# A change to a kernel

A Trainium2 kernel in Tile for eight cores. Each change is traced through the code before it is run; then its result is given, and at the end why.

## The inputs

From the reference program:

~~~python
kernel_name = 'mk_decoder_preln_d1_seqx_r4_e54141'
~~~

The reference program's inputs, by name, type and shape, before any split over the cores:

~~~text
x: bfloat16 [2, 512, 1024]
ctx_4096: bfloat16 [2, 1024, 1024]
L0_attn_Wq: bfloat16 [1024, 1024]
L0_attn_Wk: bfloat16 [1024, 256]
L0_attn_Wv: bfloat16 [1024, 256]
L0_attn_Wo: bfloat16 [1024, 1024]
L0_xattn_x1_scale: bfloat16 [1]
L0_xattn_x1_zp: bfloat16 [1]
L0_xattn_x2_scale: bfloat16 [1]
L0_xattn_x2_zp: bfloat16 [1]
L0_ffn_weight: bfloat16 [1024, 1024]
L0_ffn_bias: bfloat16 [1024]
~~~

## The kernel

This version passes the check below.

~~~python
import numpy as np
import concourse.bass as bass
import concourse.tile as tile
from concourse import mybir
from concourse.libnrt import (
    PhysicalAddress,
    get_dma_mask_from_physical,
    logical_to_physical_core_id,
)
F32 = mybir.dt.float32
BF16 = mybir.dt.bfloat16
FP16 = mybir.dt.float16
I16 = mybir.dt.int16
U8 = mybir.dt.uint8
ALU = mybir.AluOpType
ACTF = mybir.ActivationFunctionType
AX = mybir.AxisListType
ENG = mybir.EngineType
T = 512
D = 1024
NT = 4
KT = 8
HD = 32
P = 128
EPS = 1e-5
CHUNKS = (256, 256, 256, 256)
PIECES = ((0, 0, 512), (1, 0, 256), (1, 256, 256))
SM_SCALE = 1.0 / float(np.sqrt(np.float32(HD)))
def input_shard_spec():
    return {
        "x": ("core_a", None, None),
        "ctx_4096": ("core_a", None, None),
        "L0_attn_Wq": (None, ("core_b", "hbm")),
        "L0_attn_Wk": (None, ("core_b", "hbm")),
        "L0_attn_Wv": (None, ("core_b", "hbm")),
        "L0_ffn_weight": (("core_a", "core_b", "hbm"), None),
    }
def _rope_tables():
    inv = 1.0 / 500000.0 ** (np.arange(0, HD, 2, dtype=np.float32) / np.float32(HD))
    f = np.einsum("i,j->ij", np.arange(T, dtype=np.float32), inv.astype(np.float32))
    cos, sin = np.cos(f), np.sin(f)
    tab = np.concatenate([cos, cos, -sin, sin], axis=1).astype(np.float32)
    return np.ascontiguousarray(tab.reshape(NT, P, 2 * HD).transpose(1, 0, 2))
class _Peer:
    def __init__(self, arm):
        self.rank = arm.logical % 8
        self.base = arm.logical - self.rank
        self.node = arm.node_id_4
        self.phys = arm.pa.phys
    def to(self, r):
        ph = logical_to_physical_core_id(self.base + r, self.node, trn_type="TRN2")
        pa = PhysicalAddress.from_phys(ph)
        return pa.rid, pa.pnc, get_dma_mask_from_physical(self.phys, ph)
def _take(mask, taken, n):
    out = 0
    for e in range(16):
        if n and (mask & ~taken) >> e & 1:
            out |= 1 << e
            n -= 1
    assert n == 0
    return out
def kernel(tc: tile.TileContext, ins: dict, outs: list) -> None:
    nc = tc.nc
    x_d, c_d = ins["x"][0], ins["ctx_4096"][0]
    wq_d, wk_d, wv_d, wo_d = (ins["L0_attn_W" + s] for s in "qkvo")
    wf_d, bias_d = ins["L0_ffn_weight"], ins["L0_ffn_bias"]
    out_d = outs[0][:, :, :].rearrange("b t d -> (b t) d")
    rope_d = nc.inline_tensor(_rope_tables(), name="rope_tab")
    ident_np = np.eye(P, dtype=np.float32)
    ident_d = nc.inline_tensor(ident_np, name="ident_tab")
    with (
        tc.tile_pool(name="per", bufs=1) as per,
        tc.tile_pool(name="wk", bufs=2) as wk,
        tc.tile_pool(name="ps", bufs=1, space=bass.MemoryType.PSUM) as ps,
    ):
        x_sb = per.tile([P, NT, D], BF16, name="x_sb")
        wqkv = per.tile([P, KT, 384], BF16, name="wqkv")
        wo = per.tile([P, KT, D], BF16, name="wo")
        craw = per.tile([P, KT, D], BF16, name="craw")
        cu8 = per.tile([P, KT, D], U8, name="cu8")
        cq = per.tile([P, KT, D], FP16, name="cq")
        wf = per.tile([P, D], BF16, name="wf")
        wfi = per.tile([P, D], I16, name="wfi")
        wfh = per.tile([P, D], FP16, name="wfh")
        wfT = per.tile([P, KT, P], FP16, name="wfT")
        wfA = per.tile([P, 8, KT, P], FP16, name="wfA")
        bias_b = per.tile([P, D], BF16, name="bias_b")
        bias_q = per.tile([P, D], I16, name="bias_q")
        xres = per.tile([P, D], BF16, name="xres")
        rope = per.tile([P, NT, 2 * HD], F32, name="rope")
        ident_b = per.tile([P, P], BF16, name="ident_b")
        ident_h = per.tile([P, P], FP16, name="ident_h")
        sc4 = per.tile([P, 4], BF16, name="sc4")
        sc = per.tile([P, 8], F32, name="sc")
        eps_t = per.tile([P, 1], F32, name="eps_t")
        cst = per.tile([P, 2], F32, name="cst")
        vaug = per.tile([P, NT, 2, HD + 1], BF16, name="vaug")
        qkT = per.tile([P, 4, NT, P], BF16, name="qkT")
        ctxS = per.tile([P, NT, 2, P], BF16, name="ctxS")
        ctxR = per.tile([P, 4, 2, P], BF16, name="ctxR")
        x1 = per.tile([P, D], F32, name="x1")
        x2 = per.tile([P, D], F32, name="x2")
        xh = per.tile([P, D], FP16, name="xh")
        qT = per.tile([P, KT, P], FP16, name="qT")
        gath = [per.tile([P, 8, n], BF16, name=f"gath{i}") for i, n in enumerate(CHUNKS)]
        dum = per.tile([P, T], BF16, name="dum")
        for t in range(NT):
            nc.sync.dma_start(out=x_sb[:, t, :], in_=x_d[t * P : (t + 1) * P, :])
        nc.scalar.dma_start(out=wqkv[:, :, 0:256], in_=wq_d[:, :].rearrange("(p k) n -> p k n", p=P))
        nc.scalar.dma_start(out=wqkv[:, :, 256:320], in_=wk_d[:, :].rearrange("(p k) n -> p k n", p=P))
        nc.scalar.dma_start(out=wqkv[:, :, 320:384], in_=wv_d[:, :].rearrange("(p k) n -> p k n", p=P))
        nc.gpsimd.dma_start(out=ident_b[:], in_=ident_d[:, :])
        nc.gpsimd.dma_start(out=ident_h[:], in_=ident_d[:, :])
        nc.sync.dma_start(out=rope[:], in_=rope_d[:, :, :])
        for i, nm in enumerate(("x1_scale", "x1_zp", "x2_scale", "x2_zp")):
            nc.sync.dma_start(
                out=sc4[:, i : i + 1], in_=ins["L0_xattn_" + nm][:].partition_broadcast(P)
            )
        nc.sync.dma_start(out=wf[:], in_=wf_d[:, :])
        for h in range(2):
            nc.sync.dma_start(
                out=craw[:, 4 * h : 4 * h + 4, :],
                in_=c_d.rearrange("(k p) n -> p k n", p=P)[:, 4 * h : 4 * h + 4, :],
            )
        nc.sync.dma_start(out=wo[:], in_=wo_d[:, :].rearrange("(k p) n -> p k n", p=P))
        pid = nc.sync.partition_id()
        nc.sync.dma_start(out=xres[:], in_=x_d[bass.ds((pid & 3) * P, P), :])
        nc.sync.dma_start(out=bias_b[:], in_=bias_d[:].partition_broadcast(P))
        nc.scalar.preload_act_table_set("natural_log_exp_and_others")
        nc.vector.memset(eps_t[:], EPS)
        nc.vector.memset(cst[:, 0:1], float(np.log(256.0)))
        nc.vector.memset(cst[:, 1:2], -127.5 / 256.0)
        nc.vector.memset(dum[:], 0.0)
        nc.vector.memset(vaug[:], 1.0)
        nc.vector.reciprocal(sc[:, 7:8], sc4[:, 0:1])
        nc.vector.reciprocal(sc[:, 2:3], sc4[:, 2:3])
        nc.vector.tensor_scalar(sc[:, 1:2], sc4[:, 1:2], 1024.0, None, ALU.add)
        nc.vector.tensor_copy(sc[:, 3:4], sc4[:, 3:4])
        nc.vector.tensor_tensor(sc[:, 4:5], sc4[:, 0:1], sc4[:, 2:3], ALU.mult)
        nc.vector.tensor_scalar(sc[:, 5:6], sc[:, 1:2], -1.0, None, ALU.mult)
        nc.vector.tensor_scalar(sc[:, 6:7], sc4[:, 3:4], -1.0, None, ALU.mult)
        nc.scalar.activation(sc[:, 0:1], sc[:, 7:8], ACTF.Ln)
        def ln_stats(srcs):
            st = wk.tile([P, len(srcs), 6], F32, name="bnst", bufs=4)
            for i, s in enumerate(srcs):
                nc.vector.bn_stats(st[:, i, :], s)
            mv = wk.tile([P, 2], F32, name="mv", bufs=4)
            nc.vector.bn_aggr(mv[:], st[:])
            rs = wk.tile([P, 1], F32, name="rs", bufs=4)
            nc.scalar.activation(rs[:], mv[:, 1:2], ACTF.Ln, bias=eps_t[:])
            nc.scalar.activation(rs[:], rs[:], ACTF.Exp, scale=-0.5)
            return mv, rs
        with tc.collective(
            replica_groups=[list(range(8))],
            shared_outs=[wfA[:], ctxR[:]] + [g[:] for g in gath],
            sems=6,
        ) as cc:
            s_wf, s_ctx = cc.sems[0], cc.sems[1]
            s_out = cc.sems[2:6]
            for t in range(NT):
                mv, rs = ln_stats([x_sb[:, t, 0:512], x_sb[:, t, 512:1024]])
                xn = wk.tile([P, D], BF16, name="xn")
                nc.vector.tensor_scalar(
                    xn[:], x_sb[:, t, :], mv[:, 0:1], rs[:], ALU.subtract, ALU.mult
                )
                tp = ps.tile([P, KT, P], BF16, name="tp", bufs=2)
                xnv = xn[:].rearrange("p (a k) -> p k a", k=KT)
                for k in range(KT):
                    nc.tensor.transpose(tp[:, k, :], xnv[:, k, :], ident_b[:])
                xT = wk.tile([P, KT, P], BF16, name="xT")
                nc.vector.tensor_copy(xT[:, 0:4, :], tp[:, 0:4, :])
                nc.scalar.copy(xT[:, 4:8, :], tp[:, 4:8, :])
                mm = ps.tile([P, 384], F32, name="mm", bufs=1)
                for k in range(KT):
                    nc.tensor.matmul(
                        mm[:], lhsT=xT[:, k, :], rhs=wqkv[:, k, :],
                        start=(k == 0), stop=(k == KT - 1),
                    )
                qk = wk.tile([P, 10, 2, 16], BF16, name="qk")
                nc.scalar.copy(qk[:].rearrange("p a b c -> p (a b c)"), mm[:, 0:320])
                nc.scalar.copy(
                    vaug[:, t, :, 0:HD], mm[:, 320:384].rearrange("p (g d) -> p g d", g=2)
                )
                cosb = rope[:, t, 0:HD].unsqueeze(1).to_broadcast([P, 10, HD])
                r1 = wk.tile([P, 10, HD], BF16, name="r1")
                r2 = wk.tile([P, 10, 2, 16], BF16, name="r2")
                nc.vector.tensor_tensor(
                    r1[:], qk[:].rearrange("p a b c -> p a (b c)"), cosb, ALU.mult
                )
                for hf in range(2):
                    sb = rope[:, t, HD + 16 * hf : HD + 16 * hf + 16].unsqueeze(1).to_broadcast([P, 10, 16])
                    nc.vector.tensor_tensor(r2[:, :, hf, :], qk[:, :, 1 - hf, :], sb, ALU.mult)
                qr = wk.tile([P, 4, P], BF16, name="qr")
                r2f = r2[:].rearrange("p a b c -> p a (b c)")
                nc.vector.tensor_tensor(
                    qr[:, 0:2, :].rearrange("p g (h d) -> p (g h) d", d=HD),
                    r1[:, 0:8, :], r2f[:, 0:8, :], ALU.add,
                )
                for g in range(2):
                    nc.vector.tensor_tensor(
                        qr[:, 2 + g, :].rearrange("p (h d) -> p h d", d=HD),
                        r1[:, 8 + g, :].unsqueeze(1).to_broadcast([P, 4, HD]),
                        r2f[:, 8 + g, :].unsqueeze(1).to_broadcast([P, 4, HD]),
                        ALU.add,
                    )
                tq = ps.tile([P, 4, P], BF16, name="tp", bufs=2)
                for i in range(4):
                    nc.tensor.transpose(tq[:, i, :], qr[:, i, :], ident_b[:])
                nc.vector.tensor_copy(qkT[:, :, t, :], tq[:])
                pv = ps.tile([P, 8, HD + 1], F32, name="pv", bufs=1)
                w = (t + 1) * P
                for g in range(2):
                    for hh in range(2):
                        s = ps.tile([P, 2, T], F32, name="s", bufs=2)
                        for i in range(t + 1):
                            for h2 in range(2):
                                r = 32 * (2 * hh + h2)
                                nc.tensor.matmul(
                                    s[:, h2, i * P : (i + 1) * P],
                                    lhsT=qkT[r : r + 32, 2 + g, i, :],
                                    rhs=qkT[r : r + 32, g, t, :],
                                    start=True, stop=True, tile_position=(r, 0),
                                )
                        pt = wk.tile([P, 2, T], BF16, name="pt", bufs=4)
                        nc.scalar.activation(pt[:, :, 0:w], s[:, :, 0:w], ACTF.Exp, scale=SM_SCALE)
                        nc.gpsimd.affine_select(
                            pt[:, :, t * P : w], pt[:, :, t * P : w],
                            pattern=[[0, 2], [1, P]], compare_op=ALU.is_ge, fill=0.0,
                            base=0, channel_multiplier=-1,
                        )
                        for h2 in range(2):
                            for i in range(t + 1):
                                nc.tensor.matmul(
                                    pv[:, 4 * g + 2 * hh + h2, :],
                                    lhsT=pt[:, h2, i * P : (i + 1) * P],
                                    rhs=vaug[:, i, g, :],
                                    start=(i == 0), stop=(i == t),
                                )
                rl = wk.tile([P, 8], F32, name="rl", bufs=4)
                nc.vector.reciprocal(rl[:].unsqueeze(2), pv[:, :, HD : HD + 1])
                cx = wk.tile([P, 2, P], BF16, name="cx")
                nc.vector.tensor_tensor(
                    cx[:].rearrange("p g (h d) -> p (g h) d", d=HD),
                    pv[:, :, 0:HD], rl[:].unsqueeze(2).to_broadcast([P, 8, HD]), ALU.mult,
                )
                tcx = ps.tile([P, 2, P], BF16, name="tp", bufs=2)
                for g in range(2):
                    nc.tensor.transpose(tcx[:, g, :], cx[:, g, :], ident_b[:])
                nc.vector.tensor_copy(ctxS[:, t, :, :], tcx[:])
            nc.gpsimd.tensor_scalar(wfi[:], wf[:], 256.0, 0.0, ALU.mult, ALU.add)
            nc.gpsimd.tensor_copy(wfh[:], wfi[:])
            tw = ps.tile([P, KT, P], FP16, name="tp", bufs=2)
            for k in range(KT):
                nc.tensor.transpose(tw[:, k, :], wfh[:, k * P : (k + 1) * P], ident_h[:])
            nc.vector.tensor_copy(wfT[:], tw[:])
            inc = cc.remote_dma_broadcast_einops(
                wfA[:].rearrange("p r k o -> p r (k o)"), wfT[:].rearrange("p k o -> p (k o)"),
                remote_sem=s_wf, repeat="R p f -> S p R f",
            )
            cc.wait_inc(s_wf, inc, acquire=[wfA[:]])
            for k in range(KT):
                nc.gpsimd.tensor_scalar(
                    cu8[:, k, :], craw[:, k, :], sc[:, 2:3], sc[:, 3:4], ALU.mult, ALU.add
                )
                nc.gpsimd.tensor_scalar(cq[:, k, :], cu8[:, k, :], 1.0, sc[:, 6:7], ALU.mult, ALU.add)
            nc.gpsimd.tensor_scalar(bias_q[:], bias_b[:], 256.0, 0.0, ALU.mult, ALU.add)
            for arm in tc.SwitchCoreId([ENG.Pool], n=256):
                me = _Peer(arm)
                half = me.rank - me.rank % 4
                taken, trs = 0, []
                for j in range(4):
                    rid, pnc, mask = me.to(half + j)
                    m = _take(mask, taken, 4)
                    taken |= m
                    trs.append(
                        bass.RemoteDMATransfer(
                            dma_engine_mask=m,
                            srcs=[ctxS[:, j, :, :].rearrange("p g q -> p (g q)")],
                            dsts=[
                                bass.Dst(
                                    ctxR[:, me.rank % 4, :, :].rearrange("p g q -> p (g q)"),
                                    rid=rid, pnc=pnc, write_sem=s_ctx.sem,
                                )
                            ],
                        )
                    )
                cc.remote_dma_fused(trs)
            cc.wait_inc(s_ctx, 16, acquire=[ctxR[:]])
            wtile = ps.tile([P, T], F32, name="mm", bufs=1)
            def warm(n):
                for _ in range(n):
                    nc.tensor.matmul(wtile[:], lhsT=dum[:, 0:P], rhs=dum[:], start=True, stop=True)
            def rstd(st, bias):
                mv = wk.tile([P, 2], F32, name="mv", bufs=4)
                nc.vector.bn_aggr(mv[:], st[:])
                rs = wk.tile([P, 1], F32, name="rs", bufs=4)
                nc.scalar.activation(rs[:], mv[:, 1:2], ACTF.Ln, bias=eps_t[:])
                nc.scalar.activation(rs[:], rs[:], ACTF.Exp, scale=-0.5, bias=bias)
                return mv, rs
            with tc.manual_schedule(engines={ENG.PE, ENG.Activation, ENG.DVE}):
                a = ps.tile([P, 2, T], F32, name="s", bufs=2)
                st = wk.tile([P, len(PIECES), 6], F32, name="bnst2", bufs=2)
                for i, (n, c0, w) in enumerate(PIECES):
                    nc.tensor.matmul(
                        a[:, n, c0 : c0 + w], lhsT=ident_b[:],
                        rhs=xres[:, n * T + c0 : n * T + c0 + w], start=True, stop=False,
                    )
                    for k in range(KT):
                        nc.tensor.matmul(
                            a[:, n, c0 : c0 + w], lhsT=ctxR[:, k // 2, k % 2, :],
                            rhs=wo[:, k, n * T + c0 : n * T + c0 + w],
                            start=False, stop=(k == KT - 1),
                        )
                    nc.vector.bn_stats(st[:, i, :], a[:, n, c0 : c0 + w])
                    nc.scalar.copy(x1[:, n * T + c0 : n * T + c0 + w], a[:, n, c0 : c0 + w])
                warm(8)
                mv, rs = rstd(st, sc[:, 0:1])
                nb = wk.tile([P, 1], F32, name="nb", bufs=2)
                nc.vector.tensor_scalar(nb[:], mv[:, 0:1], rs[:], sc[:, 1:2], ALU.mult, ALU.subtract)
                b = ps.tile([P, 2, T], F32, name="s", bufs=2)
                tq2 = ps.tile([P, KT, P], FP16, name="tp", bufs=2)
                kk = ((0, 1), (1, 2), (2, 4), (4, 6), (6, 8))
                for k0, k1 in kk:
                    cs = slice(k0 * P, k1 * P)
                    nc.vector.tensor_scalar(xh[:, cs], x1[:, cs], rs[:], nb[:], ALU.mult, ALU.subtract)
                    nc.vector.tensor_scalar(xh[:, cs], xh[:, cs], 1024.0, 1279.0, ALU.max, ALU.min)
                    for k in range(k0, k1):
                        nc.tensor.transpose(tq2[:, k, :], xh[:, k * P : (k + 1) * P], ident_h[:])
                    nc.scalar.activation(
                        qT[:, k0:k1, :], tq2[:, k0:k1, :], ACTF.Identity, bias=sc[:, 5:6]
                    )
                    for k in range(k0, k1):
                        nc.tensor.matmul(
                            b[:, 0, :], lhsT=qT[:, k, :], rhs=cq[:, k, 0:T],
                            start=(k == 0), stop=(k == KT - 1),
                        )
                st = wk.tile([P, len(PIECES), 6], F32, name="bnst2", bufs=2)
                for i, (n, c0, w) in enumerate(PIECES):
                    cs = slice(n * T + c0, n * T + c0 + w)
                    for k in range(KT):
                        if i:
                            nc.tensor.matmul(
                                b[:, n, c0 : c0 + w], lhsT=qT[:, k, :], rhs=cq[:, k, cs],
                                start=(k == 0), stop=(k == KT - 1),
                            )
                    nc.vector.scalar_tensor_tensor(
                        x2[:, cs], b[:, n, c0 : c0 + w], sc[:, 4:5], x1[:, cs], ALU.mult, ALU.add
                    )
                    nc.vector.bn_stats(st[:, i, :], x2[:, cs])
                warm(8)
                mv, rs = rstd(st, cst[:, 0:1])
                nb = wk.tile([P, 1], F32, name="nb", bufs=2)
                nc.vector.tensor_scalar(nb[:], mv[:, 0:1], rs[:], None, ALU.mult)
                xi = per.tile([P, D], I16, name="xi")
                xT3 = per.tile([P, KT, P], FP16, name="xT3")
                tq3 = ps.tile([P, KT, P], FP16, name="tp", bufs=2)
                f = ps.tile([P, 2, T], F32, name="s", bufs=2)
                def ffn(c, k):
                    o0 = sum(CHUNKS[:c])
                    nc.tensor.matmul(
                        f[:, o0 // T, o0 % T : o0 % T + CHUNKS[c]], lhsT=xT3[:, k, :],
                        rhs=wfA[:, o0 // P : (o0 + CHUNKS[c]) // P, k, :],
                        start=(k == 0), stop=(k == KT - 1),
                    )
                for k0, k1 in kk:
                    cs = slice(k0 * P, k1 * P)
                    nc.vector.tensor_scalar(xi[:, cs], x2[:, cs], rs[:], nb[:], ALU.mult, ALU.subtract)
                    nc.vector.tensor_copy(xh[:, cs], xi[:, cs])
                    for k in range(k0, k1):
                        nc.tensor.transpose(tq3[:, k, :], xh[:, k * P : (k + 1) * P], ident_h[:])
                    nc.scalar.copy(xT3[:, k0:k1, :], tq3[:, k0:k1, :])
                    for k in range(k0, k1):
                        ffn(0, k)
                for c, w in enumerate(CHUNKS):
                    o0 = sum(CHUNKS[:c])
                    cs = slice(o0, o0 + w)
                    if c:
                        for k in range(KT):
                            ffn(c, k)
                    o1 = wk.tile([P, w], I16, name=f"o1{w}")
                    nc.scalar.activation(
                        o1[:], f[:, o0 // T, o0 % T : o0 % T + w], ACTF.Identity,
                        bias=cst[:, 1:2], scale=1.0 / 256.0,
                    )
                    o2 = wk.tile([P, w], I16, name=f"o2{w}")
                    nc.vector.tensor_tensor(o2[:], o1[:], bias_q[:, cs], ALU.add)
                    nc.vector.scalar_tensor_tensor(
                        gath[c][:, 0, :], o2[:], 1.0 / 256.0, x2[:, cs], ALU.mult, ALU.add
                    )
            for c, w in enumerate(CHUNKS):
                o0 = sum(CHUNKS[:c])
                for arm in tc.SwitchCoreId([ENG.Pool, ENG.SP], n=256):
                    me = _Peer(arm)
                    if me.rank:
                        rid, pnc, mask = me.to(0)
                        cc.remote_dma(
                            gath[c][:, me.rank, :], gath[c][:, 0, :], remote_sem=s_out[c],
                            pid=pnc, routing_id=rid, dma_engine_mask=_take(mask, 0, 8),
                        )
                    else:
                        cc.wait_inc(s_out[c], 8 * 7, acquire=[gath[c][:]])
                        nc.sync.dma_start(
                            out=out_d[:, o0 : o0 + w].rearrange("(r p) n -> p r n", p=P),
                            in_=gath[c][:],
                        )
~~~

## The check

Each version is built for the chip and then run in the instruction-level simulator with its race detector on. The run must end, and the outputs must be finite and agree with the reference within bounds. A version can fail by a data race, a semaphore race, a deadlock, NaN or inf, wrong values, a read of memory that it has not written, or a refusal by the build. The simulator fills memory that was never written with NaN and refuses most reads of bytes that still belong to an earlier tile. Tile gives a tile its slot at its first write; tiles of one tag take their slots in the order in which the code first writes them, while other ready work may be reordered; a deadlock over slots is found when the kernel is built.

## Change 1, to the kernel above

~~~diff
--- before.py
+++ after.py
@@ -1,3 +1,4 @@
+import ml_dtypes
 import numpy as np
 import concourse.bass as bass
 import concourse.tile as tile
@@ -29,7 +30,7 @@
 def input_shard_spec():
     return {
         "x": ("core_a", None, None),
-        "ctx_4096": ("core_a", None, None),
+        "ctx_4096": ("core_a", ("core_b", "hbm"), None),
         "L0_attn_Wq": (None, ("core_b", "hbm")),
         "L0_attn_Wk": (None, ("core_b", "hbm")),
         "L0_attn_Wv": (None, ("core_b", "hbm")),
@@ -39,7 +40,7 @@
     inv = 1.0 / 500000.0 ** (np.arange(0, HD, 2, dtype=np.float32) / np.float32(HD))
     f = np.einsum("i,j->ij", np.arange(T, dtype=np.float32), inv.astype(np.float32))
     cos, sin = np.cos(f), np.sin(f)
-    tab = np.concatenate([cos, cos, -sin, sin], axis=1).astype(np.float32)
+    tab = np.concatenate([cos, cos, -sin, sin], axis=1).astype(np.float16)
     return np.ascontiguousarray(tab.reshape(NT, P, 2 * HD).transpose(1, 0, 2))
 class _Peer:
     def __init__(self, arm):
@@ -66,19 +67,20 @@
     wf_d, bias_d = ins["L0_ffn_weight"], ins["L0_ffn_bias"]
     out_d = outs[0][:, :, :].rearrange("b t d -> (b t) d")
     rope_d = nc.inline_tensor(_rope_tables(), name="rope_tab")
-    ident_np = np.eye(P, dtype=np.float32)
-    ident_d = nc.inline_tensor(ident_np, name="ident_tab")
+    identh_d = nc.inline_tensor(np.eye(P, dtype=np.float16), name="identh_tab")
+    identb_d = nc.inline_tensor(np.eye(P, dtype=np.float32).astype(ml_dtypes.bfloat16), name="identb_tab")
     with (
         tc.tile_pool(name="per", bufs=1) as per,
         tc.tile_pool(name="wk", bufs=2) as wk,
-        tc.tile_pool(name="ps", bufs=1, space=bass.MemoryType.PSUM) as ps,
     ):
         x_sb = per.tile([P, NT, D], BF16, name="x_sb")
         wqkv = per.tile([P, KT, 384], BF16, name="wqkv")
         wo = per.tile([P, KT, D], BF16, name="wo")
-        craw = per.tile([P, KT, D], BF16, name="craw")
-        cu8 = per.tile([P, KT, D], U8, name="cu8")
-        cq = per.tile([P, KT, D], FP16, name="cq")
+        craw = per.tile([P, 2, D], BF16, name="craw")
+        cu8 = per.tile([P, 2, D], U8, name="cu8")
+        cq = per.tile([P, 4, 2, D], FP16, name="cq")
+        cmy = per.tile([P, 2, D], FP16, name="cmy")
+        rl_all = per.tile([P, NT, 8], F32, name="rl_all")
         wf = per.tile([P, D], BF16, name="wf")
         wfi = per.tile([P, D], I16, name="wfi")
         wfh = per.tile([P, D], FP16, name="wfh")
@@ -87,7 +89,7 @@
         bias_b = per.tile([P, D], BF16, name="bias_b")
         bias_q = per.tile([P, D], I16, name="bias_q")
         xres = per.tile([P, D], BF16, name="xres")
-        rope = per.tile([P, NT, 2 * HD], F32, name="rope")
+        rope = per.tile([P, NT, 2 * HD], FP16, name="rope")
         ident_b = per.tile([P, P], BF16, name="ident_b")
         ident_h = per.tile([P, P], FP16, name="ident_h")
         sc4 = per.tile([P, 4], BF16, name="sc4")
@@ -104,27 +106,27 @@
         qT = per.tile([P, KT, P], FP16, name="qT")
         gath = [per.tile([P, 8, n], BF16, name=f"gath{i}") for i, n in enumerate(CHUNKS)]
         dum = per.tile([P, T], BF16, name="dum")
-        for t in range(NT):
+        def ld_x(t):
             nc.sync.dma_start(out=x_sb[:, t, :], in_=x_d[t * P : (t + 1) * P, :])
-        nc.scalar.dma_start(out=wqkv[:, :, 0:256], in_=wq_d[:, :].rearrange("(p k) n -> p k n", p=P))
-        nc.scalar.dma_start(out=wqkv[:, :, 256:320], in_=wk_d[:, :].rearrange("(p k) n -> p k n", p=P))
-        nc.scalar.dma_start(out=wqkv[:, :, 320:384], in_=wv_d[:, :].rearrange("(p k) n -> p k n", p=P))
-        nc.gpsimd.dma_start(out=ident_b[:], in_=ident_d[:, :])
-        nc.gpsimd.dma_start(out=ident_h[:], in_=ident_d[:, :])
-        nc.sync.dma_start(out=rope[:], in_=rope_d[:, :, :])
+        ld_x(0)
+        ld_x(1)
+        nc.sync.dma_start(out=wqkv[:, :, 0:256], in_=wq_d[:, :].rearrange("(p k) n -> p k n", p=P))
+        ld_x(2)
+        nc.sync.dma_start(out=wqkv[:, :, 256:320], in_=wk_d[:, :].rearrange("(p k) n -> p k n", p=P))
+        nc.sync.dma_start(out=wqkv[:, :, 320:384], in_=wv_d[:, :].rearrange("(p k) n -> p k n", p=P))
+        ld_x(3)
+        nc.scalar.dma_start(out=ident_b[:], in_=identb_d[:, :])
+        nc.scalar.dma_start(out=ident_h[:], in_=identh_d[:, :])
+        nc.scalar.dma_start(out=rope[:], in_=rope_d[:, :, :])
+        nc.sync.dma_start(out=wf[:], in_=wf_d[:, :])
         for i, nm in enumerate(("x1_scale", "x1_zp", "x2_scale", "x2_zp")):
-            nc.sync.dma_start(
+            nc.gpsimd.dma_start(
                 out=sc4[:, i : i + 1], in_=ins["L0_xattn_" + nm][:].partition_broadcast(P)
             )
-        nc.sync.dma_start(out=wf[:], in_=wf_d[:, :])
-        for h in range(2):
-            nc.sync.dma_start(
-                out=craw[:, 4 * h : 4 * h + 4, :],
-                in_=c_d.rearrange("(k p) n -> p k n", p=P)[:, 4 * h : 4 * h + 4, :],
-            )
-        nc.sync.dma_start(out=wo[:], in_=wo_d[:, :].rearrange("(k p) n -> p k n", p=P))
+        nc.sync.dma_start(out=craw[:], in_=c_d.rearrange("(k p) n -> p k n", p=P))
         pid = nc.sync.partition_id()
         nc.sync.dma_start(out=xres[:], in_=x_d[bass.ds((pid & 3) * P, P), :])
+        nc.sync.dma_start(out=wo[:], in_=wo_d[:, :].rearrange("(k p) n -> p k n", p=P))
         nc.sync.dma_start(out=bias_b[:], in_=bias_d[:].partition_broadcast(P))
         nc.scalar.preload_act_table_set("natural_log_exp_and_others")
         nc.vector.memset(eps_t[:], EPS)
@@ -132,14 +134,15 @@
         nc.vector.memset(cst[:, 1:2], -127.5 / 256.0)
         nc.vector.memset(dum[:], 0.0)
         nc.vector.memset(vaug[:], 1.0)
-        nc.vector.reciprocal(sc[:, 7:8], sc4[:, 0:1])
-        nc.vector.reciprocal(sc[:, 2:3], sc4[:, 2:3])
-        nc.vector.tensor_scalar(sc[:, 1:2], sc4[:, 1:2], 1024.0, None, ALU.add)
-        nc.vector.tensor_copy(sc[:, 3:4], sc4[:, 3:4])
-        nc.vector.tensor_tensor(sc[:, 4:5], sc4[:, 0:1], sc4[:, 2:3], ALU.mult)
-        nc.vector.tensor_scalar(sc[:, 5:6], sc[:, 1:2], -1.0, None, ALU.mult)
-        nc.vector.tensor_scalar(sc[:, 6:7], sc4[:, 3:4], -1.0, None, ALU.mult)
-        nc.scalar.activation(sc[:, 0:1], sc[:, 7:8], ACTF.Ln)
+        def prep_scalars():
+            nc.vector.reciprocal(sc[:, 7:8], sc4[:, 0:1])
+            nc.vector.reciprocal(sc[:, 2:3], sc4[:, 2:3])
+            nc.vector.tensor_scalar(sc[:, 1:2], sc4[:, 1:2], 1024.0, None, ALU.add)
+            nc.vector.tensor_copy(sc[:, 3:4], sc4[:, 3:4])
+            nc.vector.tensor_tensor(sc[:, 4:5], sc4[:, 0:1], sc4[:, 2:3], ALU.mult)
+            nc.vector.tensor_scalar(sc[:, 5:6], sc[:, 1:2], -1.0, None, ALU.mult)
+            nc.vector.tensor_scalar(sc[:, 6:7], sc4[:, 3:4], -1.0, None, ALU.mult)
+            nc.scalar.activation(sc[:, 0:1], sc[:, 7:8], ACTF.Ln)
         def ln_stats(srcs):
             st = wk.tile([P, len(srcs), 6], F32, name="bnst", bufs=4)
             for i, s in enumerate(srcs):
@@ -152,118 +155,211 @@
             return mv, rs
         with tc.collective(
             replica_groups=[list(range(8))],
-            shared_outs=[wfA[:], ctxR[:]] + [g[:] for g in gath],
-            sems=6,
+            shared_outs=[wfA[:], ctxR[:], cq[:]] + [g[:] for g in gath],
+            sems=7,
         ) as cc:
             s_wf, s_ctx = cc.sems[0], cc.sems[1]
-            s_out = cc.sems[2:6]
-            for t in range(NT):
-                mv, rs = ln_stats([x_sb[:, t, 0:512], x_sb[:, t, 512:1024]])
-                xn = wk.tile([P, D], BF16, name="xn")
-                nc.vector.tensor_scalar(
-                    xn[:], x_sb[:, t, :], mv[:, 0:1], rs[:], ALU.subtract, ALU.mult
-                )
-                tp = ps.tile([P, KT, P], BF16, name="tp", bufs=2)
-                xnv = xn[:].rearrange("p (a k) -> p k a", k=KT)
-                for k in range(KT):
-                    nc.tensor.transpose(tp[:, k, :], xnv[:, k, :], ident_b[:])
-                xT = wk.tile([P, KT, P], BF16, name="xT")
-                nc.vector.tensor_copy(xT[:, 0:4, :], tp[:, 0:4, :])
-                nc.scalar.copy(xT[:, 4:8, :], tp[:, 4:8, :])
-                mm = ps.tile([P, 384], F32, name="mm", bufs=1)
-                for k in range(KT):
-                    nc.tensor.matmul(
-                        mm[:], lhsT=xT[:, k, :], rhs=wqkv[:, k, :],
-                        start=(k == 0), stop=(k == KT - 1),
-                    )
-                qk = wk.tile([P, 10, 2, 16], BF16, name="qk")
-                nc.scalar.copy(qk[:].rearrange("p a b c -> p (a b c)"), mm[:, 0:320])
-                nc.scalar.copy(
-                    vaug[:, t, :, 0:HD], mm[:, 320:384].rearrange("p (g d) -> p g d", g=2)
-                )
-                cosb = rope[:, t, 0:HD].unsqueeze(1).to_broadcast([P, 10, HD])
-                r1 = wk.tile([P, 10, HD], BF16, name="r1")
-                r2 = wk.tile([P, 10, 2, 16], BF16, name="r2")
-                nc.vector.tensor_tensor(
-                    r1[:], qk[:].rearrange("p a b c -> p a (b c)"), cosb, ALU.mult
-                )
-                for hf in range(2):
-                    sb = rope[:, t, HD + 16 * hf : HD + 16 * hf + 16].unsqueeze(1).to_broadcast([P, 10, 16])
-                    nc.vector.tensor_tensor(r2[:, :, hf, :], qk[:, :, 1 - hf, :], sb, ALU.mult)
-                qr = wk.tile([P, 4, P], BF16, name="qr")
-                r2f = r2[:].rearrange("p a b c -> p a (b c)")
-                nc.vector.tensor_tensor(
-                    qr[:, 0:2, :].rearrange("p g (h d) -> p (g h) d", d=HD),
-                    r1[:, 0:8, :], r2f[:, 0:8, :], ALU.add,
-                )
-                for g in range(2):
+            s_cq = cc.sems[2]
+            s_out = cc.sems[3:7]
+            def tile_attention(ps):
+                rs_t, xn_t, xT_t, mm_t, qk_t, s_t, pt_t, pv_t = {}, {}, {}, {}, {}, {}, {}, {}
+                def warm(n):
+                    wt = ps.tile([P, T], F32, name="mm", bufs=1)
+                    for _ in range(n):
+                        nc.tensor.matmul(wt[:], lhsT=dum[:, 0:P], rhs=dum[:], start=True, stop=True)
+                def stats(t):
+                    rs_t[t] = ln_stats([x_sb[:, t, 0:512], x_sb[:, t, 512:1024]])
+                def norm(t):
+                    mv, rs = rs_t[t]
+                    xn_t[t] = wk.tile([P, D], BF16, name="xn")
+                    nc.vector.tensor_scalar(
+                        xn_t[t][:], x_sb[:, t, :], mv[:, 0:1], rs[:], ALU.subtract, ALU.mult
+                    )
+                def trans(t):
+                    tp = ps.tile([P, KT, P], BF16, name="tp", bufs=2)
+                    xnv = xn_t[t][:].rearrange("p (a k) -> p k a", k=KT)
+                    for k in range(KT):
+                        nc.tensor.transpose(tp[:, k, :], xnv[:, k, :], ident_b[:])
+                    xT_t[t] = wk.tile([P, KT, P], BF16, name="xT")
+                    nc.vector.tensor_copy(xT_t[t][:, 0:4, :], tp[:, 0:4, :])
+                    nc.scalar.copy(xT_t[t][:, 4:8, :], tp[:, 4:8, :])
+                def qkv(t):
+                    mm_t[t] = ps.tile([P, 384], F32, name="mm", bufs=1)
+                    for k in range(KT):
+                        nc.tensor.matmul(
+                            mm_t[t][:], lhsT=xT_t[t][:, k, :], rhs=wqkv[:, k, :],
+                            start=(k == 0), stop=(k == KT - 1),
+                        )
+                def evac(t, eng):
+                    mm = mm_t[t]
+                    qk_t[t] = wk.tile([P, 10, 2, 16], BF16, name="qk")
+                    eng(qk_t[t][:].rearrange("p a b c -> p (a b c)"), mm[:, 0:320])
+                    eng(vaug[:, t, :, 0:HD], mm[:, 320:384].rearrange("p (g d) -> p g d", g=2))
+                def ropes(t):
+                    qk = qk_t[t]
+                    cosb = rope[:, t, 0:HD].unsqueeze(1).to_broadcast([P, 10, HD])
+                    r1 = wk.tile([P, 10, HD], BF16, name="r1")
+                    r2 = wk.tile([P, 10, 2, 16], BF16, name="r2")
                     nc.vector.tensor_tensor(
-                        qr[:, 2 + g, :].rearrange("p (h d) -> p h d", d=HD),
-                        r1[:, 8 + g, :].unsqueeze(1).to_broadcast([P, 4, HD]),
-                        r2f[:, 8 + g, :].unsqueeze(1).to_broadcast([P, 4, HD]),
-                        ALU.add,
-                    )
-                tq = ps.tile([P, 4, P], BF16, name="tp", bufs=2)
-                for i in range(4):
-                    nc.tensor.transpose(tq[:, i, :], qr[:, i, :], ident_b[:])
-                nc.vector.tensor_copy(qkT[:, :, t, :], tq[:])
-                pv = ps.tile([P, 8, HD + 1], F32, name="pv", bufs=1)
-                w = (t + 1) * P
-                for g in range(2):
-                    for hh in range(2):
-                        s = ps.tile([P, 2, T], F32, name="s", bufs=2)
+                        r1[:], qk[:].rearrange("p a b c -> p a (b c)"), cosb, ALU.mult
+                    )
+                    for hf in range(2):
+                        sb = rope[:, t, HD + 16 * hf : HD + 16 * hf + 16]
+                        sb = sb.unsqueeze(1).to_broadcast([P, 10, 16])
+                        nc.vector.tensor_tensor(r2[:, :, hf, :], qk[:, :, 1 - hf, :], sb, ALU.mult)
+                    qr = wk.tile([P, 4, P], BF16, name="qr")
+                    r2f = r2[:].rearrange("p a b c -> p a (b c)")
+                    nc.vector.tensor_tensor(
+                        qr[:, 0:2, :].rearrange("p g (h d) -> p (g h) d", d=HD),
+                        r1[:, 0:8, :], r2f[:, 0:8, :], ALU.add,
+                    )
+                    for g in range(2):
+                        nc.vector.tensor_tensor(
+                            qr[:, 2 + g, :].rearrange("p (h d) -> p h d", d=HD),
+                            r1[:, 8 + g, :].unsqueeze(1).to_broadcast([P, 4, HD]),
+                            r2f[:, 8 + g, :].unsqueeze(1).to_broadcast([P, 4, HD]),
+                            ALU.add,
+                        )
+                    qk_t[t] = qr
+                def qtrans(t):
+                    tq = ps.tile([P, 4, P], BF16, name="tp", bufs=2)
+                    for i in range(4):
+                        nc.tensor.transpose(tq[:, i, :], qk_t[t][:, i, :], ident_b[:])
+                    nc.vector.tensor_copy(qkT[:, :, t, :], tq[:])
+                def scores(t, j):
+                    g, hh = divmod(j, 2)
+                    w = (t + 1) * P
+                    s = ps.tile([P, 2, T], F32, name="s", bufs=2)
+                    for i in range(t + 1):
+                        for h2 in range(2):
+                            r = 32 * (2 * hh + h2)
+                            nc.tensor.matmul(
+                                s[:, h2, i * P : (i + 1) * P],
+                                lhsT=qkT[r : r + 32, 2 + g, i, :],
+                                rhs=qkT[r : r + 32, g, t, :],
+                                start=True, stop=True, tile_position=(r, 0),
+                            )
+                    pt = wk.tile([P, 2, T], BF16, name="pt", bufs=4)
+                    nc.scalar.activation(pt[:, :, 0:w], s[:, :, 0:w], ACTF.Exp, scale=SM_SCALE)
+                    nc.gpsimd.affine_select(
+                        pt[:, :, t * P : w], pt[:, :, t * P : w],
+                        pattern=[[0, 2], [1, P]], compare_op=ALU.is_ge, fill=0.0,
+                        base=0, channel_multiplier=-1,
+                    )
+                    pt_t[t, j] = pt
+                def values(t, j):
+                    g, hh = divmod(j, 2)
+                    if j == 0:
+                        pv_t[t] = ps.tile([P, 8, HD + 1], F32, name="pv", bufs=1)
+                    for h2 in range(2):
                         for i in range(t + 1):
-                            for h2 in range(2):
-                                r = 32 * (2 * hh + h2)
-                                nc.tensor.matmul(
-                                    s[:, h2, i * P : (i + 1) * P],
-                                    lhsT=qkT[r : r + 32, 2 + g, i, :],
-                                    rhs=qkT[r : r + 32, g, t, :],
-                                    start=True, stop=True, tile_position=(r, 0),
+                            nc.tensor.matmul(
+                                pv_t[t][:, 2 * j + h2, :],
+                                lhsT=pt_t[t, j][:, h2, i * P : (i + 1) * P],
+                                rhs=vaug[:, i, g, :],
+                                start=(i == 0), stop=(i == t),
+                            )
+                def context(t):
+                    rl, pv = rl_all[:, t, :], pv_t[t]
+                    nc.vector.reciprocal(rl.unsqueeze(2), pv[:, :, HD : HD + 1])
+                    cx = wk.tile([P, 2, P], BF16, name="cx")
+                    nc.vector.tensor_tensor(
+                        cx[:].rearrange("p g (h d) -> p (g h) d", d=HD),
+                        pv[:, :, 0:HD], rl.unsqueeze(2).to_broadcast([P, 8, HD]), ALU.mult,
+                    )
+                    tcx = ps.tile([P, 2, P], BF16, name="tp", bufs=2)
+                    for g in range(2):
+                        nc.tensor.transpose(tcx[:, g, :], cx[:, g, :], ident_b[:])
+                    nc.vector.tensor_copy(ctxS[:, t, :, :], tcx[:])
+                def ffn_weight():
+                    nc.gpsimd.tensor_scalar(wfi[:], wf[:], 256.0, 0.0, ALU.mult, ALU.add)
+                    nc.gpsimd.tensor_copy(wfh[:], wfi[:])
+                def ffn_weight_t():
+                    tw = ps.tile([P, KT, P], FP16, name="tp", bufs=2)
+                    for k in range(KT):
+                        nc.tensor.transpose(tw[:, k, :], wfh[:, k * P : (k + 1) * P], ident_h[:])
+                    nc.vector.tensor_copy(wfT[:], tw[:])
+                    inc = cc.remote_dma_broadcast_einops(
+                        wfA[:].rearrange("p r k o -> p r (k o)"), wfT[:].rearrange("p k o -> p (k o)"),
+                        remote_sem=s_wf, repeat="R p f -> S p R f",
+                    )
+                    cc.wait_inc(s_wf, inc, acquire=[wfA[:]])
+                def ctx_quant():
+                    for k in range(2):
+                        nc.gpsimd.tensor_scalar(
+                            cu8[:, k, :], craw[:, k, :], sc[:, 2:3], sc[:, 3:4], ALU.mult, ALU.add
+                        )
+                        nc.gpsimd.tensor_scalar(
+                            cmy[:, k, :], cu8[:, k, :], 1.0, sc[:, 6:7], ALU.mult, ALU.add
+                        )
+                    nc.gpsimd.tensor_scalar(bias_q[:], bias_b[:], 256.0, 0.0, ALU.mult, ALU.add)
+                def ctx_send():
+                    for arm in tc.SwitchCoreId([ENG.Pool], n=256):
+                        me = _Peer(arm)
+                        half = me.rank - me.rank % 4
+                        taken, trs = 0, []
+                        for j in range(4):
+                            rid, pnc, mask = me.to(half + j)
+                            m = _take(mask, taken, 4)
+                            taken |= m
+                            trs.append(
+                                bass.RemoteDMATransfer(
+                                    dma_engine_mask=m,
+                                    srcs=[cmy[:].rearrange("p k n -> p (k n)")],
+                                    dsts=[
+                                        bass.Dst(
+                                            cq[:, me.rank % 4, :, :].rearrange("p k n -> p (k n)"),
+                                            rid=rid, pnc=pnc, write_sem=s_cq.sem,
+                                        )
+                                    ],
                                 )
-                        pt = wk.tile([P, 2, T], BF16, name="pt", bufs=4)
-                        nc.scalar.activation(pt[:, :, 0:w], s[:, :, 0:w], ACTF.Exp, scale=SM_SCALE)
-                        nc.gpsimd.affine_select(
-                            pt[:, :, t * P : w], pt[:, :, t * P : w],
-                            pattern=[[0, 2], [1, P]], compare_op=ALU.is_ge, fill=0.0,
-                            base=0, channel_multiplier=-1,
-                        )
-                        for h2 in range(2):
-                            for i in range(t + 1):
-                                nc.tensor.matmul(
-                                    pv[:, 4 * g + 2 * hh + h2, :],
-                                    lhsT=pt[:, h2, i * P : (i + 1) * P],
-                                    rhs=vaug[:, i, g, :],
-                                    start=(i == 0), stop=(i == t),
-                                )
-                rl = wk.tile([P, 8], F32, name="rl", bufs=4)
-                nc.vector.reciprocal(rl[:].unsqueeze(2), pv[:, :, HD : HD + 1])
-                cx = wk.tile([P, 2, P], BF16, name="cx")
-                nc.vector.tensor_tensor(
-                    cx[:].rearrange("p g (h d) -> p (g h) d", d=HD),
-                    pv[:, :, 0:HD], rl[:].unsqueeze(2).to_broadcast([P, 8, HD]), ALU.mult,
-                )
-                tcx = ps.tile([P, 2, P], BF16, name="tp", bufs=2)
-                for g in range(2):
-                    nc.tensor.transpose(tcx[:, g, :], cx[:, g, :], ident_b[:])
-                nc.vector.tensor_copy(ctxS[:, t, :, :], tcx[:])
-            nc.gpsimd.tensor_scalar(wfi[:], wf[:], 256.0, 0.0, ALU.mult, ALU.add)
-            nc.gpsimd.tensor_copy(wfh[:], wfi[:])
-            tw = ps.tile([P, KT, P], FP16, name="tp", bufs=2)
-            for k in range(KT):
-                nc.tensor.transpose(tw[:, k, :], wfh[:, k * P : (k + 1) * P], ident_h[:])
-            nc.vector.tensor_copy(wfT[:], tw[:])
-            inc = cc.remote_dma_broadcast_einops(
-                wfA[:].rearrange("p r k o -> p r (k o)"), wfT[:].rearrange("p k o -> p (k o)"),
-                remote_sem=s_wf, repeat="R p f -> S p R f",
-            )
-            cc.wait_inc(s_wf, inc, acquire=[wfA[:]])
-            for k in range(KT):
-                nc.gpsimd.tensor_scalar(
-                    cu8[:, k, :], craw[:, k, :], sc[:, 2:3], sc[:, 3:4], ALU.mult, ALU.add
-                )
-                nc.gpsimd.tensor_scalar(cq[:, k, :], cu8[:, k, :], 1.0, sc[:, 6:7], ALU.mult, ALU.add)
-            nc.gpsimd.tensor_scalar(bias_q[:], bias_b[:], 256.0, 0.0, ALU.mult, ALU.add)
+                            )
+                        cc.remote_dma_fused(trs)
+                    cc.wait_inc(s_cq, 16, acquire=[cq[:]])
+                units = [(t, j) for t in range(NT) for j in range(4)]
+                before = {
+                    4: lambda: qtrans(1),
+                    5: lambda: (qkv(2), evac(2, nc.vector.tensor_copy), trans(3)),
+                    7: lambda: ropes(2),
+                    8: lambda: (qtrans(2), qkv(3), evac(3, nc.vector.tensor_copy)),
+                    9: lambda: (context(0), ropes(3)),
+                    11: lambda: (ffn_weight(), ffn_weight_t(), prep_scalars(), context(1)),
+                    12: lambda: qtrans(3),
+                    13: lambda: (ctx_quant(), ctx_send()),
+                    14: lambda: context(2),
+                }
+                warm(10)
+                stats(0)
+                stats(1)
+                norm(0)
+                trans(0)
+                norm(1)
+                stats(2)
+                qkv(0)
+                evac(0, nc.scalar.copy)
+                trans(1)
+                norm(2)
+                ropes(0)
+                qkv(1)
+                evac(1, nc.scalar.copy)
+                qtrans(0)
+                trans(2)
+                scores(0, 0)
+                scores(0, 1)
+                stats(3)
+                norm(3)
+                ropes(1)
+                for i, (t, j) in enumerate(units):
+                    if i + 2 < len(units):
+                        before.get(i + 2, lambda: None)()
+                        scores(*units[i + 2])
+                    values(t, j)
+                context(3)
+            with (
+                tc.tile_pool(name="psA", bufs=1, space=bass.MemoryType.PSUM) as ps,
+                tc.manual_schedule(engines={ENG.PE, ENG.Activation, ENG.DVE, ENG.Pool}),
+            ):
+                tile_attention(ps)
             for arm in tc.SwitchCoreId([ENG.Pool], n=256):
                 me = _Peer(arm)
                 half = me.rank - me.rank % 4
@@ -286,7 +382,6 @@
                     )
                 cc.remote_dma_fused(trs)
             cc.wait_inc(s_ctx, 16, acquire=[ctxR[:]])
-            wtile = ps.tile([P, T], F32, name="mm", bufs=1)
             def warm(n):
                 for _ in range(n):
                     nc.tensor.matmul(wtile[:], lhsT=dum[:, 0:P], rhs=dum[:], start=True, stop=True)
@@ -297,27 +392,31 @@
                 nc.scalar.activation(rs[:], mv[:, 1:2], ACTF.Ln, bias=eps_t[:])
                 nc.scalar.activation(rs[:], rs[:], ACTF.Exp, scale=-0.5, bias=bias)
                 return mv, rs
-            with tc.manual_schedule(engines={ENG.PE, ENG.Activation, ENG.DVE}):
-                a = ps.tile([P, 2, T], F32, name="s", bufs=2)
+            with (
+                tc.tile_pool(name="psB", bufs=1, space=bass.MemoryType.PSUM) as ps,
+                tc.manual_schedule(engines={ENG.PE, ENG.Activation, ENG.DVE}),
+            ):
+                wtile = ps.tile([P, T], F32, name="wt", bufs=1)
+                a = [ps.tile([P, T], F32, name="acc", bufs=5) for _ in PIECES]
                 st = wk.tile([P, len(PIECES), 6], F32, name="bnst2", bufs=2)
                 for i, (n, c0, w) in enumerate(PIECES):
                     nc.tensor.matmul(
-                        a[:, n, c0 : c0 + w], lhsT=ident_b[:],
+                        a[i][:, 0:w], lhsT=ident_b[:],
                         rhs=xres[:, n * T + c0 : n * T + c0 + w], start=True, stop=False,
                     )
                     for k in range(KT):
                         nc.tensor.matmul(
-                            a[:, n, c0 : c0 + w], lhsT=ctxR[:, k // 2, k % 2, :],
+                            a[i][:, 0:w], lhsT=ctxR[:, k // 2, k % 2, :],
                             rhs=wo[:, k, n * T + c0 : n * T + c0 + w],
                             start=False, stop=(k == KT - 1),
                         )
-                    nc.vector.bn_stats(st[:, i, :], a[:, n, c0 : c0 + w])
-                    nc.scalar.copy(x1[:, n * T + c0 : n * T + c0 + w], a[:, n, c0 : c0 + w])
+                    nc.vector.bn_stats(st[:, i, :], a[i][:, 0:w])
+                    nc.scalar.copy(x1[:, n * T + c0 : n * T + c0 + w], a[i][:, 0:w])
                 warm(8)
                 mv, rs = rstd(st, sc[:, 0:1])
                 nb = wk.tile([P, 1], F32, name="nb", bufs=2)
                 nc.vector.tensor_scalar(nb[:], mv[:, 0:1], rs[:], sc[:, 1:2], ALU.mult, ALU.subtract)
-                b = ps.tile([P, 2, T], F32, name="s", bufs=2)
+                b = [ps.tile([P, T], F32, name="acc", bufs=5) for _ in PIECES]
                 tq2 = ps.tile([P, KT, P], FP16, name="tp", bufs=2)
                 kk = ((0, 1), (1, 2), (2, 4), (4, 6), (6, 8))
                 for k0, k1 in kk:
@@ -331,7 +430,7 @@
                     )
                     for k in range(k0, k1):
                         nc.tensor.matmul(
-                            b[:, 0, :], lhsT=qT[:, k, :], rhs=cq[:, k, 0:T],
+                            b[0][:], lhsT=qT[:, k, :], rhs=cq[:, k // 2, k % 2, 0:T],
                             start=(k == 0), stop=(k == KT - 1),
                         )
                 st = wk.tile([P, len(PIECES), 6], F32, name="bnst2", bufs=2)
@@ -340,11 +439,11 @@
                     for k in range(KT):
                         if i:
                             nc.tensor.matmul(
-                                b[:, n, c0 : c0 + w], lhsT=qT[:, k, :], rhs=cq[:, k, cs],
+                                b[i][:, 0:w], lhsT=qT[:, k, :], rhs=cq[:, k // 2, k % 2, cs],
                                 start=(k == 0), stop=(k == KT - 1),
                             )
                     nc.vector.scalar_tensor_tensor(
-                        x2[:, cs], b[:, n, c0 : c0 + w], sc[:, 4:5], x1[:, cs], ALU.mult, ALU.add
+                        x2[:, cs], b[i][:, 0:w], sc[:, 4:5], x1[:, cs], ALU.mult, ALU.add
                     )
                     nc.vector.bn_stats(st[:, i, :], x2[:, cs])
                 warm(8)
@@ -354,11 +453,11 @@
                 xi = per.tile([P, D], I16, name="xi")
                 xT3 = per.tile([P, KT, P], FP16, name="xT3")
                 tq3 = ps.tile([P, KT, P], FP16, name="tp", bufs=2)
-                f = ps.tile([P, 2, T], F32, name="s", bufs=2)
+                f = [ps.tile([P, T], F32, name="acc", bufs=5) for _ in CHUNKS]
                 def ffn(c, k):
                     o0 = sum(CHUNKS[:c])
                     nc.tensor.matmul(
-                        f[:, o0 // T, o0 % T : o0 % T + CHUNKS[c]], lhsT=xT3[:, k, :],
+                        f[c][:, 0 : CHUNKS[c]], lhsT=xT3[:, k, :],
                         rhs=wfA[:, o0 // P : (o0 + CHUNKS[c]) // P, k, :],
                         start=(k == 0), stop=(k == KT - 1),
                     )
@@ -379,7 +478,7 @@
                             ffn(c, k)
                     o1 = wk.tile([P, w], I16, name=f"o1{w}")
                     nc.scalar.activation(
-                        o1[:], f[:, o0 // T, o0 % T : o0 % T + w], ACTF.Identity,
+                        o1[:], f[c][:, 0:w], ACTF.Identity,
                         bias=cst[:, 1:2], scale=1.0 / 256.0,
                     )
                     o2 = wk.tile([P, w], I16, name=f"o2{w}")
~~~

### Trace

1. The diff, in order.
 - `ctx_4096` is sharded a second time over `("core_b", "hbm")`; each core now holds a quarter of the 1024 rows.
 - The rope table and tile become FP16. Two identity tables (FP16, BF16) replace the FP32 one.
 - The `ps` pool leaves the outer `with`. `craw` and `cu8` shrink to two row blocks, `cq` becomes `[P, 4, 2, D]`, and `cmy` and `rl_all` are new.
 - Loads are reordered and moved among queues; the scalar preparation moves into `prep_scalars()`.
 - `cq[:]` joins `shared_outs`, with `sems=7`, `s_cq = cc.sems[2]` and `s_out = cc.sems[3:7]`.
 - The attention loop is cut into helpers and software-pipelined in `tile_attention`, under pool `psA` and a manual schedule for PE, Activation, DVE and Pool. Tags: `tp` 2, `mm` 1, `s` 2, `pv` 1.
 - The tail uses pool `psB`: `wt` 1, `acc` 5, `tp` 2, with one accumulator per piece or chunk.

2. Shard and gather. Each core receives 1024 / 4 = 256 rows, so `c_d.rearrange("(k p) n -> p k n", p=P)` has k = 2, matching `craw [P, 2, D]`. Core r writes `cq[:, me.rank % 4, :, :]`, and the tail reads `cq[:, k // 2, k % 2, ...]`; k = 0 is (0,0), k = 5 is (2,1), k = 7 is (3,1). Global row block 2r + k is the right one. Closed.

3. Semaphores. Each of four senders in a half uses `_take(mask, taken, 4)`, and the receiver waits for 16 on `s_cq`. That is the same arithmetic as `s_ctx`, 4 senders × 4 engines. Indices 0, 1, 2 and 3:7 are disjoint and number seven. Closed.

4. Plain copies. The FP16 rope table goes into an FP16 tile and the BF16 and FP16 identities into tiles of their own dtypes, all from the scalar queue. The Trainium skill's DMA page allows a casting DMA only from GpSimd; none of these casts. Closed.

5. PSUM space. `psA`: `tp` is 8 × 128 × 2 = 2048 B, two slots, 2 banks; `mm` 1 bank; `s` is 2 × 512 × 4 = 4096 B, two slots, 4 banks; `pv` is 8 × 33 × 4 = 1056 B, padded to 1 bank. Total 8. `psB`: 1 + 5 + 2 = 8. The Trainium skill's PSUM page gives 8 banks per partition, so both pools fit exactly, and a second `pv` slot would not.

6. Short-lived tags. `mm`: the warm tile, then `qkv(0)`, `evac(0)`, `qkv(1)`, `evac(1)`, then `qkv(2)`, `evac(2)` at key 5 and `qkv(3)`, `evac(3)` at key 8; every reader precedes the next writer. `s`: unit i + 2 reuses the slot of unit i, whose `Exp` was written earlier. `pt`, four slots: unit i + 2 reuses unit i − 2, whose `values` came earlier. `qk`: `evac(2)` follows `ropes(0)`, and `evac(3)` follows `ropes(1)`. `tp` tiles are each evacuated in the helper that fills them. All closed.

7. Operands before use. `qtrans(1)` is at key 4 and `scores(1,0)` is unit 4. `ropes(2)` at 7 precedes `qtrans(2)` at 8. `ropes(3)` at 9 precedes `qtrans(3)` at 12. `prep_scalars` at 11 precedes `ctx_quant` at 13. Closed.

8. The tag `pv`, with `bufs=1`. Does the reader of each tile precede the first write of the next? The writer is `if j == 0: pv_t[t] = ps.tile([P, 8, HD + 1], F32, name="pv", bufs=1)` followed by the value matmuls. The last reader is `context(t)`, with `nc.vector.reciprocal(...)` and the `tensor_tensor` on `pv[:, :, 0:HD]`. The loop runs `before.get(i + 2, ...)()`, then `scores(*units[i + 2])`, then `values(t, j)`.
 - i = 0 to 3: `values(0, 0..3)` fill `pv_t[0]`. Keys 4 and 5 run at i = 2 and 3; neither holds a `context`.
 - i = 4: key 6 is absent, then `scores(1,2)`, then `values(1,0)`, the first write of `pv_t[1]`.
 - i = 7: key 9 runs `context(0)`, the last reader of `pv_t[0]`.
 So `pv_t[1]` needs the only slot three trips before the code that releases it.

9. Could `context(0)` run ahead and free the slot? PE and DVE are both in `manual_schedule(engines={ENG.PE, ENG.Activation, ENG.DVE, ENG.Pool})`, so their instructions keep the written order. On DVE, before `context(0)`, stand the `tensor_copy` of `qtrans(2)` and `evac(3, nc.vector.tensor_copy)` from key 8, i = 6. The copies wait for the PE transposes of `qtrans(2)` and the matmuls of `qkv(3)`, which stand on PE behind `values(1,0)`. And `values(1,0)` waits for `context(0)` on DVE. The cycle closes: PE `values(1,0)` → DVE `context(0)` → DVE copies of key 8 → PE `qtrans(2)` → PE `values(1,0)`.

10. The later trips. `values(2,0)` runs at i = 8, while `context(1)` is at key 11, i = 9, so it has the same inversion. `values(3,0)` runs at i = 12, and key 14 with `context(2)` runs at i = 12 ahead of it, so that one is in order. Two of three handovers are inverted. The new `rl_all` keeps only the reciprocals, written inside `context` itself, so it does not free the slot sooner.

11. The tail. `acc` has five slots: `a` takes three, `b` three, `f` four. The fourth write, `b[0]`, needs `a[0]`, read by `bn_stats` and `scalar.copy` earlier; `b[1]` and `b[2]` likewise follow. `f[0]` to `f[3]` reuse slots of `a[1]`, `a[2]`, `b[0]` and `b[1]`, all read by then. Nothing opposes this.

12. Weighing. Data placement, semaphore counts, bank totals and operand order close. The single `pv` slot is requested by `values(1,0)` before `context(0)` is written, and the fixed orders of PE and DVE leave no schedule that breaks the cycle. That is certain and is met while slots are assigned in the build, ahead of any run. The forecast is a deadlock over the slot of `pv`.

Verdict before the run: it deadlocks (chance of passing: 3 in 100).

### Result

The version deadlocked.

~~~text
concourse.bass_interp.DeadlockException: Deadlock detected!
Tile pv_393 (needed by I-394, InstMatmult from kernel.py::256) is waiting for a slot of tag 'pv' (without tag= or offset=, a tile's tag is its name) of pool 'psA' (bufs=1); all of that tag's slots are held by pv_324.
If the tiles on a line above must be live at the same time, raise bufs= for their tag or give some of them another tag.
Core 0, ins I-395, InstMatmult from kernel.py::256 deadlocked waiting for instruction I-394, InstMatmult from kernel.py::256 to start in instruction I-395
Core 0, ins I-396, InstMatmult from kernel.py::256 deadlocked waiting for instruction I-395, InstMatmult from kernel.py::256 to start in instruction I-396
Core 0, ins I-408, InstMatmult from kernel.py::236 deadlocked waiting for instruction I-397, InstMatmult from kernel.py::256 to start in instruction I-408
Core 0, ins I-409, InstMatmult from kernel.py::236 deadlocked waiting for instruction I-408, InstMatmult from kernel.py::236 to start in instruction I-409
Core 0, ins I-410, InstMatmult from kernel.py::236 deadlocked waiting for instruction I-409, InstMatmult from kernel.py::236 to start in instruction I-410
Core 0, ins I-411, InstMatmult from kernel.py::236 deadlocked waiting for instruction I-408, InstMatmult from kernels/tile_own_1
~~~

## Trying a fix

Steps 8 to 10 found this fault. `pv_393`, first written by I-394 at line 256, is the tile of `values(1,0)`; `pv_324`, which holds the only slot of `psA`, is the tile that `context(0)` reads. `context(1)` needs the same earlier place before `values(2,0)`.

~~~diff
--- before.py
+++ after.py
@@ -321,8 +321,10 @@
                     4: lambda: qtrans(1),
                     5: lambda: (qkv(2), evac(2, nc.vector.tensor_copy), trans(3)),
+                    6: lambda: context(0),
                     7: lambda: ropes(2),
                     8: lambda: (qtrans(2), qkv(3), evac(3, nc.vector.tensor_copy)),
-                    9: lambda: (context(0), ropes(3)),
-                    11: lambda: (ffn_weight(), ffn_weight_t(), prep_scalars(), context(1)),
+                    9: lambda: ropes(3),
+                    10: lambda: context(1),
+                    11: lambda: (ffn_weight(), ffn_weight_t(), prep_scalars()),
                     12: lambda: qtrans(3),
                     13: lambda: (ctx_quant(), ctx_send()),
~~~

Keys 6 and 10 run at i = 4 and 8, after `values(0,3)` and `values(1,3)` and before `values(1,0)` and `values(2,0)`, so each handover of `pv` now follows its last read. `tp`, `cx` and the other tags still have readers before reuse, and PSUM stays at 8 banks. What remains is a fault that the deadlock hid, such as the sends placed inside the manual schedule of Pool or the FP16 rope table; neither shows a defect on reading. Chance of passing: 77 in 100.

The patched version passed the check.

The pass confirms that moving both reads cures the deadlock in the check; it was not run on a chip, and neither move was tested alone. In the cause, "the only slot of `psA`" is false: it is the only slot of tag `pv`, as `psA` also serves `tp`, `mm` and `s`. The `tcx` transposes moved too, now ahead of `scores(1,2)` and `scores(2,2)` on PE. Only the `pv` reads had to move.

## Why change 1 failed

The deciding rule, that a tile gets its slot at its first write and that tiles of a tag are first written in code order, is in the check's text. It closes a cycle here only with the fixed orders of PE and DVE that step 9 follows. The message reports the wait for the held slot and matmuls that wait one behind another; as printed it breaks off, and the DVE side of the cycle is read from the code. In the earlier kernel the readers of `pv` followed its writes inside the same trip, before the next trip's write.

The build stops while the instructions are being ordered, so no program exists and nothing reaches a chip.

The trace in hindsight. Steps 8 and 9 decided it. Step 10's second inversion follows from the code and was moved by the same patch; no run showed it by itself.

Step 11 is false in "The fourth write, `b[0]`, needs `a[0]`" and in "`b[1]` and `b[2]` likewise". With five `acc` slots, `a` fills three, `b[0]` and `b[1]` take the free fourth and fifth, and within `b` only `b[2]`, the sixth, reuses a slot, that of `a[0]`. Its list for `f` is right.

The patched version leaves the shard, semaphore, copy and bank changes untouched, so the conclusions of steps 2 to 5 hold in the simulator.

To carry over. When a loop is software-pipelined under a manual schedule, write out for each tag of n slots, in SBUF or PSUM, where a tile is first written and where the tile n places before it is last read. Writing that reader first is the simple safe order. If it is written later, and all of the tag's other slots stay held as well, neither the reader nor anything that stands before it on its fixed-order engine may wait, directly or through other engines, for that first write or for work placed behind it.
